# A change to a kernel

A Trainium2 kernel in Tile for eight cores. Each change is traced through the code before it is run; then its result is given, and at the end why.

## The inputs

From the reference program:

~~~python
kernel_name = 'mk_flamingo_gated_d2_seqx_r8_c36bc8'
~~~

The reference program's inputs, by name, type and shape, before any split over the cores:

~~~text
x: bfloat16 [8, 56, 128]
ctx_1024: bfloat16 [8, 1500, 128]
g_xattn: bfloat16 [2]
g_ffn: bfloat16 [2]
L0_xattn_Wq: bfloat16 [128, 128]
L0_xattn_bq: bfloat16 [128]
L0_xattn_Wk: bfloat16 [128, 128]
L0_xattn_bk: bfloat16 [128]
L0_xattn_Wv: bfloat16 [128, 128]
L0_xattn_bv: bfloat16 [128]
L0_xattn_Wo: bfloat16 [128, 128]
L0_xattn_bo: bfloat16 [128]
L0_ffn_Wr: bfloat16 [128, 8]
L0_ffn_W1: bfloat16 [8, 128, 512]
L0_ffn_b1: bfloat16 [8, 512]
L0_ffn_W2: bfloat16 [8, 512, 128]
L0_ffn_b2: bfloat16 [8, 128]
L1_xattn_Wk: bfloat16 [128, 128]
L1_xattn_Wv: bfloat16 [128, 128]
L1_xattn_bv: bfloat16 [128]
L1_xattn_Wq: bfloat16 [128, 128]
L1_xattn_bq: bfloat16 [128]
L1_xattn_Wo: bfloat16 [128, 128]
L1_xattn_bo: bfloat16 [128]
L1_ffn_w1: bfloat16 [512, 128]
L1_ffn_conv_w: bfloat16 [512, 1, 3]
L1_ffn_conv_b: bfloat16 [512]
L1_ffn_w2: bfloat16 [128, 512]
~~~

## The kernel

This version passes the check below.

~~~python
import numpy as np
import ml_dtypes
import concourse.bass as bass
import concourse.tile as tile
from concourse import mybir
F32 = mybir.dt.float32
BF = mybir.dt.bfloat16
F16 = mybir.dt.float16
ALU = mybir.AluOpType
ACT = mybir.ActivationFunctionType
AX = mybir.AxisListType
S = 56
D = 128
H = 16
E = 8
NT = 12
KT = 125
NK = 1500
EPS = 1e-5
MAGIC = 12582912.0
LNEXP = "natural_log_exp_and_others"
def input_shard_spec():
    b = ("core_a", "core_b", "hbm")
    return {"x": (b, None, None), "ctx_1024": (b, None, None)}
def kernel(tc, ins, outs):
    nc = tc.nc
    V, A, G, T = nc.vector, nc.scalar, nc.gpsimd, nc.tensor
    out = outs[0]
    p = np.arange(128)
    cb = np.zeros((128, 128 + 448), np.float32)
    cb[:, 0:128] = np.arange(128)[None, :]
    diag = np.full((128, E, S), 99.0, np.float32)
    for t in range(S):
        diag[t, :, t] = np.arange(E)
    cb[:, 128:] = diag.reshape(128, -1)
    const_b = nc.inline_tensor(cb.astype(ml_dtypes.bfloat16), "const_b")
    with (
        tc.sbuf_pool(name="w", bufs=1) as wp,
        tc.sbuf_pool(name="s", bufs=1) as sp,
        tc.psum_pool(name="pacc", bufs=1) as pacc,
        tc.psum_pool(name="pm", bufs=3, reuse_waits="tile") as pm,
    ):
        kept = {}
        sfx = [""]
        def W(name, shape, dt=BF):
            if name not in kept:
                kept[name] = wp.tile(shape, dt, name=name)
            return kept[name]
        def st(name, shape, dt=F32):
            return sp.tile(shape, dt, name=name + sfx[0])
        def mps(name, shape, dt=F32):
            return pm.tile(shape, dt, name=name, tag="m")
        psc_cm = tc.psum_pool(name="psc", bufs=2)
        psc = psc_cm.__enter__()
        sched = tc.manual_schedule()
        sched.__enter__()
        x_sb = W("x_sb", [S, D])
        ctx = W("ctx", [KT, NT, D])
        ctx_d = ins["ctx_1024"][0].rearrange("(p t) d -> p t d", t=NT)
        wq, wk, wv, wo = (W("w" + n, [D, D]) for n in "qkvo")
        cB = W("cB", [128, 576])
        dma = nc.sync.dma_start
        dma(out=x_sb[:], in_=ins["x"][0])
        dma(out=ctx[:, 0:2, :], in_=ctx_d[:, 0:2, :])
        dma(out=wk[:], in_=ins["L0_xattn_Wk"][:, :])
        dma(out=wq[:], in_=ins["L0_xattn_Wq"][:, :])
        dma(out=ctx[:, 2:6, :], in_=ctx_d[:, 2:6, :])
        dma(out=wv[:], in_=ins["L0_xattn_Wv"][:, :])
        dma(out=ctx[:, 6:12, :], in_=ctx_d[:, 6:12, :])
        dma(out=wo[:], in_=ins["L0_xattn_Wo"][:, :])
        wr = W("wr", [D, E])
        dma(out=wr[:], in_=ins["L0_ffn_Wr"][:, :])
        lwk, lwv, lwq, lwo = (W("l" + n, [D, D]) for n in ("wk", "wv", "wq", "wo"))
        f1 = W("f1", [128, 4, D])
        f2 = W("f2", [D, 512])
        cw = W("cw", [128, 4, 3])
        dma(out=f1[:], in_=ins["L1_ffn_w1"].rearrange("(p c) d -> p c d", c=4))
        dma(out=f2[:], in_=ins["L1_ffn_w2"][:, :])
        dma(out=cw[:], in_=ins["L1_ffn_conv_w"].rearrange("(p c) o k -> p c (o k)", c=4))
        for t_, k_ in ((lwk, "Wk"), (lwq, "Wq"), (lwo, "Wo"), (lwv, "Wv")):
            dma(out=t_[:], in_=ins["L1_xattn_" + k_][:, :])
        dma(out=cB[:], in_=const_b[:, :])
        w1 = W("w1", [D, E, 512])
        w2 = W("w2", [128, E, 4, D])
        w1d = ins["L0_ffn_W1"].rearrange("e d f -> d e f")
        w2d = ins["L0_ffn_W2"].rearrange("e (p c) d -> p e c d", c=4)
        for i in range(2):
            dma(out=w1[:, 4 * i:4 * i + 4], in_=w1d[:, 4 * i:4 * i + 4])
        for i in range(4):
            dma(out=w2[:, 2 * i:2 * i + 2], in_=w2d[:, 2 * i:2 * i + 2])
        row_list = [
            ("bq", "L0_xattn_bq", 128), ("gx", "g_xattn", 2), ("gf", "g_ffn", 2), ("bv", "L0_xattn_bv", 128),
            ("bo", "L0_xattn_bo", 128), ("bv1", "L1_xattn_bv", 128), ("bq1", "L1_xattn_bq", 128),
            ("bo1", "L1_xattn_bo", 128), ("cvb", "L1_ffn_conv_b", 512),
        ]
        rows = W("rows", [1, sum(n for _, _, n in row_list)])
        ro = {}
        off = 0
        for nm_, key, n in row_list:
            ro[nm_] = (off, n, key)
            off += n
        def row(nm_):
            o, n, _ = ro[nm_]
            return rows[0:1, o:o + n]
        def load_row(nm_, eng=G):
            eng.dma_start(out=row(nm_), in_=ins[ro[nm_][2]][:].unsqueeze(0))
        ones_b = W("ones_b", [128, 128])
        V.memset(ones_b[:], 1.0)
        zero_b = W("zero_b", [128, 128])
        V.memset(zero_b[:], 0.0)
        bank = pacc.tile([128, 512], F32, name="bank")
        def warm(*ns, into=bank):
            for n in ns:
                T.matmul(into[:, 256:256 + n], zero_b[:], ones_b[:, 0:1].to_broadcast([128, n]), start=True, stop=True,
                         skip_group_check=True)
        warm(*([256] * 10))
        epsc = W("epsc", [128, 1], F32)
        V.memset(epsc[:], EPS)
        ctxT = W("ctxT", [D, 1504])
        V.memset(ctxT[:, NK:1504], 0.0)
        kT = W("kT", [D, 1504])
        V.memset(kT[:, NK:1504], 0.0)
        vvX = W("vvX", [KT, NT, 272])
        onX = W("onX", [KT, 56])
        V.memset(vvX[:].bitcast(F32), 0.0)
        V.memset(onX[:], 0.0)
        V.memset(onX[:, 24:32], 1.0)
        idb_t = W("idb", [128, 128])
        G.affine_select(out=idb_t[:], in_=ones_b[:], pattern=[[-1, 128]], compare_op=ALU.is_equal,
                        fill=0.0, base=0, channel_multiplier=1)
        idb = idb_t[:]
        load_row("bq")
        hm0 = W("hm0", [128, H])
        G.affine_select(out=hm0[:], in_=ones_b[:, 0:H], pattern=[[-8, H]],
                        compare_op=ALU.is_ge, fill=0.0, base=0, channel_multiplier=1)
        hm1 = W("hm1", [128, H])
        G.affine_select(out=hm1[:], in_=hm0[:], pattern=[[8, H]],
                        compare_op=ALU.is_ge, fill=0.0, base=7, channel_multiplier=-1)
        hmask = W("hmask", [128, 8, S])
        for hh in range(2):
            G.tensor_copy(hmask[64 * hh:64 * hh + 64],
                          hm1[64 * hh:64 * hh + 64, 8 * hh:8 * hh + 8].unsqueeze(2).to_broadcast([64, 8, S]))
        for nm_ in ("gx", "gf", "bv", "bv1", "bq1", "bo"):
            load_row(nm_)
        for nm_ in ("bo1", "cvb"):
            load_row(nm_)
        idf_t = W("idf", [128, 128], F32)
        G.tensor_copy(idf_t[:], idb)
        idf = idf_t[:]
        ones_f = W("ones_f", [128, 128], F32)
        G.memset(ones_f[:], 1.0)
        b1 = W("b1", [128, 512])
        b2 = W("b2", [128, D])
        G.memset(b1[:], 0.0)
        G.memset(b2[:], 0.0)
        G.dma_start(out=b1[0:E, :], in_=ins["L0_ffn_b1"][:, :])
        G.dma_start(out=b2[0:E, :], in_=ins["L0_ffn_b2"][:, :])
        cmat = W("cmat", [128, 128])
        G.tensor_scalar(cmat[:], idb, -1.0 / D, None, ALU.add)
        oh = W("oh", [S, 128])
        G.memset(oh[:], 0.0)
        ohs = W("ohs", [S, 128])
        G.memset(ohs[:], 0.0)
        idh = W("idh", [S, S], F16)
        G.tensor_copy(idh[:], idb[0:S, 0:S])
        xqT = W("xqT", [D, 58], BF)
        G.memset(xqT[:], 0.0)
        xc3 = W("xc3", [S, 129], F32)
        G.memset(xc3[:, 128:129], float(1e-5 * np.sqrt(EPS)))
        am2 = W("am2", [S, 3], F32)
        G.memset(am2[:, 2:3], 1e-5)
        m15 = W("m15", [128, 1], F32)
        G.memset(m15[:], -1536.0)
        p15 = W("p15", [128, 1], F32)
        G.memset(p15[:], 1536.0)
        cvb = W("cvb_r", [1, 4, 128])
        G.tensor_copy(cvb[:], row("cvb").rearrange("o (p c) -> o c p", c=4))
        A.preload_act_table_set(LNEXP)
        def rstd(name, src, scale):
            l = st(name + "_ln", [S, 1])
            A.activation(l[:], src, ACT.Ln, bias=epsc[0:S], scale=scale)
            r = st(name + "_r", [S, 1])
            A.activation(r[:], l[:], ACT.Exp, scale=-0.5)
            return r
        def stats(name, ap):
            b6 = st(name + "_b6", [S, 6])
            V.bn_stats(b6[:], ap)
            mv = st(name + "_mv", [S, 2])
            V.bn_aggr(mv[:], b6[:])
            return mv
        CK = [(0, 2), (2, 4), (6, 4), (10, 2)]
        def ctx_t(c):
            t0, n = CK[c]
            cps = mps("ctxT_ps", [128, 4, 128], BF)
            for j in range(n):
                T.transpose(cps[:, j, 0:KT], ctx[:, t0 + j, :], idb[0:KT, 0:KT])
            return cps
        def ctx_ev(c, cps, cp):
            t0, n = CK[c]
            cp(ctxT[:, KT * t0:KT * (t0 + n)].rearrange("p (j k) -> p j k", j=n), cps[:, 0:n, 0:KT])
        def k_proj(c):
            t0, n = CK[c]
            kps = mps("k_ps", [128, 500])
            T.matmul(kps[:, 0:KT * n], wk[:], ctxT[:, KT * t0:KT * (t0 + n)], start=True, stop=True)
            return kps
        def k_ev(c, kps, cp):
            t0, n = CK[c]
            cp(kT[:, KT * t0:KT * (t0 + n)], kps[:, 0:KT * n])
        def v_proj(c):
            t0, n = CK[c]
            vps = mps("v_ps", [128, 4, 128])
            for j in range(n):
                t = t0 + j
                T.matmul(vps[:, j, :], ctxT[:, KT * t:KT * t + 128], wv[:], start=True, stop=True)
            dst = vvX[:, t0:t0 + n, 0:256].rearrange("p t (w y) -> p t w y", y=32)[:, :, :, 0:16]
            V.tensor_copy(dst, vps[0:KT, 0:n, :].rearrange("p t (w y) -> p t w y", y=16))
        mv = stats("l1", x_sb[:])
        r0 = rstd("l1", mv[:, 1:2], 1.0)
        cps = ctx_t(0)
        ctx_ev(0, cps, A.copy)
        warm(256, 256, 128)
        xh = st("xh", [S, D], BF)
        V.tensor_scalar_sub(xh[:], x_sb[:], mv[:, 0:1])
        Dr0 = st("Dr0", [S, S], BF)
        V.tensor_scalar_mul(Dr0[:], idb[0:S, 0:S], r0[:])
        xhT_ps = mps("xhT_ps", [128, S])
        T.matmul(xhT_ps[:], xh[:], Dr0[:], start=True, stop=True)
        kps = k_proj(0)
        k_ev(0, kps, A.copy)
        xhT = st("xhT", [D, S], BF)
        V.tensor_copy(xhT[:], xhT_ps[:])
        qT_ps = mps("qT_ps", [128, S])
        T.matmul(qT_ps[:], row("bq"), ones_b[0:1, 0:S], start=True, stop=False)
        T.matmul(qT_ps[:], wq[:], xhT[:], start=False, stop=True)
        qblk = st("qblk", [D, 8, S], BF)
        V.tensor_tensor(qblk[:], qT_ps[:].unsqueeze(1).to_broadcast([D, 8, S]), hmask[:], op=ALU.mult)
        cps = ctx_t(1)
        ctx_ev(1, cps, A.copy)
        cps = ctx_t(2)
        ctx_ev(2, cps, V.tensor_copy)
        sc_t = {}
        pT_t = {}
        acc = bank[:, 0:2 * S].rearrange("p (w s) -> p w s", w=2)
        den = bank[:, 2 * S:3 * S]
        SC0 = float(1.0 / np.sqrt(8.0))
        def scores(t):
            sc = psc.tile([128, 2, 512], F32, name="sc", tag="sc")
            n = KT if t == 1 else 128
            for hh in range(2):
                T.matmul(sc[0:n, hh, 0:448], kT[64 * hh:64 * hh + 64, KT * t:KT * t + n], qblk[64 * hh:64 * hh + 64],
                         start=True, stop=True, tile_position=(64 * hh, 0))
            sc_t[t] = sc
        def expo(t, split=False):
            pT = wp.tile([KT, H * S], BF, name="pT", tag="pT", bufs=5)
            if split:
                for hh in range(2):
                    A.activation(pT[:, 448 * hh:448 * hh + 448], sc_t[t][0:KT, hh, 0:448], ACT.Exp, scale=SC0)
            else:
                A.activation(pT[:].rearrange("p (a b) -> p a b", a=2), sc_t[t][0:KT, :, 0:448], ACT.Exp, scale=SC0)
            pT_t[t] = pT
        def pv(t):
            pT = pT_t[t]
            for g in range(2):
                for j in range(4):
                    h = 4 * j + 2 * g
                    T.matmul(acc[32 * j:32 * j + 32], vvX[:, t, 64 * j + 16 * g:64 * j + 16 * g + 32],
                             pT[:, S * h:S * h + 2 * S], start=(t == 0 and g == 0), stop=(t == NT - 1 and g == 1),
                             tile_position=(0, 32 * j), skip_group_check=True)
            for i in range(4):
                for j in range(4):
                    h = 4 * j + i
                    T.matmul(den[32 * j:32 * j + 32], onX[:, 24 - 8 * i:56 - 8 * i], pT[:, S * h:S * h + S],
                             start=False, stop=(t == NT - 1 and i == 3), tile_position=(0, 32 * j),
                             skip_group_check=True)
        scores(0)
        expo(0)
        kps = k_proj(1)
        k_ev(1, kps, V.tensor_copy)
        scores(1)
        expo(1)
        v_proj(0)
        cps = ctx_t(3)
        ctx_ev(3, cps, V.tensor_copy)
        def f0():
            kps = k_proj(2)
            k_ev(2, kps, V.tensor_copy)
        def f0b():
            v_proj(1)
        def f1_():
            kps = k_proj(3)
            k_ev(3, kps, V.tensor_copy)
        def f1b():
            v_proj(2)
        def f1c():
            v_proj(3)
            V.tensor_scalar(ajunk[:], f1[:].rearrange("p c d -> p (c d)"), 0.0, None, ALU.max, ALU.add,
                            accum_out=asum[:, 0:1])
            V.tensor_scalar(ajunk[:], f2[:], 0.0, None, ALU.max, ALU.add, accum_out=asum[:, 1:2])
        ajunk = W("ajunk", [128, 512])
        asum = W("asum", [128, 2], F32)
        tg = W("tg", [128, 4], F32)
        bc2 = W("bc2", [128, 3])
        bvb = W("bvb", [128, 2, S])
        woX = W("woX", [D, 2, 256])
        par = W("par", [128, 2], F32)
        wst = W("wst", [D, 6], F32)
        wst2 = W("wst2", [D, 2], F32)
        def f2_():
            ws_ps = mps("ws_ps", [128, 2])
            for i in range(2):
                for c in range(4):
                    lw = f1[:, c, :] if i == 0 else f2[:, 128 * c:128 * c + 128]
                    T.matmul(ws_ps[:, i:i + 1], lw, ones_b[:, 0:1], start=(c == 0), stop=(c == 3))
            V.scalar_tensor_tensor(asum[:], asum[:], 2.0, ws_ps[:], ALU.mult, ALU.subtract)
        def f2b():
            tg_ps = mps("tg_ps", [128, 4])
            o = ro["gx"][0]
            T.matmul(tg_ps[:], ones_b[0:1, :], rows[0:1, o:o + 4], start=True, stop=True)
            A.activation(tg[:], tg_ps[:], ACT.Exp, scale=2.0)
            bc2_ps = mps("bc2_ps", [128, 3])
            for i, n_ in enumerate(("bv", "bv1", "bq1")):
                T.matmul(bc2_ps[:, i:i + 1], row(n_), ones_b[0:1, 0:1], start=True, stop=True)
            V.tensor_copy(bc2[:], bc2_ps[:])
            V.tensor_scalar_add(tg[:], tg[:], 1.0)
            V.tensor_copy(bvb[:], bc2[:, 0:2].unsqueeze(2).to_broadcast([128, 2, S]))
            V.reciprocal(tg[:], tg[:])
            V.bn_stats(wst[:], wo[:])
            V.tensor_scalar(tg[:], tg[:], -2.0, 1.0, ALU.mult, ALU.add)
            V.bn_aggr(wst2[:], wst[:])
            V.tensor_reduce(par[:], hm1[:].rearrange("p (a b) -> p b a", b=2), AX.X, ALU.add)
            for i in range(2):
                G.tensor_scalar(woX[:, i, 0:128], wo[:], par[:, i:i + 1], None, ALU.mult)
            for i in range(2):
                G.tensor_scalar(woX[:, i, 128:256], wo[:], wst2[:, 0:1], par[:, i:i + 1], ALU.subtract, ALU.mult)
        am = W("am", [128, 2], F32)
        ws = W("ws", [128, 2], F32)
        xr = W("xr", [S, 2, D], F32)
        wrc = W("wrc", [D, E], F32)
        def f3_():
            c0_ps = mps("c0_ps", [S, 128])
            T.matmul(c0_ps[:], bvb[:, 0, :], wo[:], start=True, stop=False)
            T.matmul(c0_ps[:], ones_b[0:1, 0:S], row("bo"), start=False, stop=True)
            wrs_ps = mps("wrs_ps", [128, E])
            T.matmul(wrs_ps[:], ones_b[:], wr[:], start=True, stop=True)
            V.scalar_tensor_tensor(xr[:, 0, :], c0_ps[:], tg[0:S, 0:1], x_sb[:], ALU.mult, ALU.add)
            V.scalar_tensor_tensor(wrc[:], wrs_ps[:], -1.0 / D, wr[:], ALU.mult, ALU.add)
        def f3b():
            am_ps = mps("am_ps", [128, 2])
            T.matmul(am_ps[:], ones_f[:], asum[:], start=True, stop=True)
            V.tensor_scalar(am[:], am_ps[:], 1.0 / 65536.0, 1e-5, ALU.mult, ALU.max)
            V.reciprocal(ws[:], am[:])
        t1a, t1b, t1 = (W("t1" + n, [128, 512]) for n in ("a", "b", ""))
        t2a, t2b, t2 = (W("t2" + n, [128, 512]) for n in ("a", "b", ""))
        cwf = W("cwf", [128, 4, 3], F32)
        tks = [W("tk%d" % k, [128, 4, D]) for k in range(3)]
        f1v = f1[:].rearrange("p c d -> p (c d)")
        def tap(k):
            G.tensor_tensor(tks[k][:], t1[:].rearrange("p (c d) -> p c d", c=4),
                            cwf[:, :, k:k + 1].to_broadcast([128, 4, D]), op=ALU.mult)
        xrT = W("xrT", [D, S], F32)
        bqk = W("bqk", [D, S])
        fsc = W("fsc", [128, 1], F32)
        def f4_():
            xrT_ps = mps("xrT_ps", [128, S])
            T.transpose(xrT_ps[:], xr[:, 0, :], idf[0:S, 0:S])
            V.tensor_copy(xrT[:], xrT_ps[:])
            xmv = stats("xr", xr[:, 0, :])
            V.tensor_scalar_sub(xr[:, 1, :], xr[:, 0, :], xmv[:, 0:1])
        for n, fs in enumerate(((f0, f0b), (f1_, f1b), (f1c, f2b), (f2_,), (f3_,))):
            scores(2 * n + 2)
            expo(2 * n + 2)
            for f in fs:
                f()
            scores(2 * n + 3)
            expo(2 * n + 3)
            if n == 4:
                f3b()
                f4_()
            pv(2 * n)
            pv(2 * n + 1)
        pv(10)
        pv(11)
        psc_cm.__exit__(None, None, None)
        pt_cm = tc.psum_pool(name="pt", bufs=4, reuse_waits="tile")
        pt = pt_cm.__enter__()
        def tps(name, shape, dt=F32):
            return pt.tile(shape, dt, name=name, tag="t")
        flag = []
        tot = W("tot", [1, 1], mybir.dt.int32)
        xo = W("xo", [S, D])
        def neg_max_row(name, mx3, n):
            mx = st(name + "_m", [n, 1], BF)
            V.tensor_reduce(mx[:], mx3[:], AX.X, ALU.max)
            r_ps = bank[0:1, 384:384 + n]
            T.matmul(r_ps, mx[:], idb[0:n, 0:n], start=True, stop=True)
            r = st(name, [1, n], BF)
            V.tensor_scalar_mul(r[:], r_ps, -1.0)
            return r[:]
        Mb = W("Mb", [D, D])
        Mc = W("Mc", [D, D])
        lwoT = W("lwoT", [D, 256])
        Nb = W("Nb", [D, 256])
        c1 = W("c1", [S, D], F32)
        def tail(safe):
            if not safe:
                G.tensor_scalar(t2a[:], f2[:], ws[:, 1:2], 0.5, ALU.mult, ALU.is_gt)
            rec = st("rec", [128, S])
            V.reciprocal(rec[:], den)
            if not safe:
                cl0 = st("cl0", [128, S])
                ok0 = st("ok0", [128, S], BF)
            nm = st("nm", [128, 2, S], BF)
            V.tensor_tensor(nm[:], acc, rec[:].unsqueeze(1).to_broadcast([128, 2, S]), op=ALU.mult)
            if not safe:
                V.tensor_scalar(t1a[:], f1v, ws[:, 0:1], 0.5, ALU.mult, ALU.is_gt)
            wps = {}
            def w1k_t(k):
                wps[k] = mps("w1k_ps", [128, 4, 128], BF)
                for c in range(4):
                    T.transpose(wps[k][:, c, :], tks[k][:, c, :], idb)
            def w1k_build(k):
                w1k_t(k)
                V.tensor_copy(w1k[:, k], wps[k][:])
            w1k = W("w1k", [D, 3, 4, 128])
            if not safe:
                M_ps = mps("M_ps", [128, 128])
                T.matmul(M_ps[:], lwq[:], lwk[:], start=True, stop=True)
                A.copy(Mb[:], M_ps[:])
                woT_ps = mps("woT_ps", [128, 256])
                T.matmul(woT_ps[:, 0:128], lwo[:], idb, start=True, stop=True)
                T.matmul(woT_ps[:, 128:256], lwo[:], cmat[:], start=True, stop=True)
                wt = tps("wt", [128, 512])
                warm(256, 256, 256, into=wt)
                A.copy(lwoT[:], woT_ps[:])
                Mc_ps = mps("Mc_ps", [128, 128])
                T.matmul(Mc_ps[:], cmat[:], Mb[:], start=True, stop=True)
                A.copy(Mc[:], Mc_ps[:])
                N_ps = mps("N_ps", [128, 256])
                T.matmul(N_ps[:], lwv[:], lwoT[:], start=True, stop=True)
                A.activation(Nb[:], N_ps[:], ACT.Copy, scale=tg[:, 1:2])
                warm(128, into=wt)
            x1T_ps = tps("x1T_ps", [128, S])
            for i in range(2):
                T.matmul(x1T_ps[:], woX[:, i, 0:128], nm[:, i], start=(i == 0), stop=(i == 1))
            x1_ps = tps("x1_ps", [S, 128])
            for i in range(2):
                T.matmul(x1_ps[:], nm[:, i], woX[:, i, 128:256], start=(i == 0), stop=(i == 1))
            if not safe:
                warm(256, 256, into=wt)
            x1T = st("x1T", [D, S])
            V.scalar_tensor_tensor(x1T[:], x1T_ps[:], tg[:, 0:1], xrT[:], ALU.mult, ALU.add)
            xc1 = st("xc1", [S, D])
            V.scalar_tensor_tensor(xc1[:], x1_ps[:], tg[0:S, 0:1], xr[:, 1, :], ALU.mult, ALU.add)
            rl_ps = tps("rl_ps", [S, E])
            T.matmul(rl_ps[:], x1T[:], wrc[:], start=True, stop=True)
            if not safe:
                c1_ps = tps("c1_ps", [S, 128])
                T.matmul(c1_ps[:], bvb[:, 1, :], lwoT[:, 0:128], start=True, stop=False)
                T.matmul(c1_ps[:], ones_b[0:1, 0:S], row("bo1"), start=False, stop=True)
                bqk_ps = mps("bqk_ps", [128, 1])
                T.matmul(bqk_ps[:], lwk[:], bc2[:, 2:3], start=True, stop=True)
            warm(*([256] * 6))
            sq = st("sq", [S, D])
            ss1 = st("ss1", [S, 1])
            A.activation(sq[:], xc1[:], ACT.Square, accum_out=ss1[:])
            r1 = rstd("l2", ss1[:], 1.0 / D)
            m8 = st("m8", [S, 8])
            V.max(m8[:], rl_ps[:])
            ix = st("ix", [S, 8], mybir.dt.uint32)
            V.max_index(ix[:], m8[:], rl_ps[:])
            z0 = st("z0", [S, E])
            V.tensor_scalar_sub(z0[:], rl_ps[:], m8[:, 0:1])
            ixf = st("ixf", [S, 1])
            V.tensor_copy(ixf[:], ix[:, 0:1])
            xh1 = st("xh1", [S, D], BF)
            A.activation(xh1[:], xc1[:], ACT.Copy, scale=r1[:])
            ex = st("ex", [S, E])
            esum = st("esum", [S, 1])
            A.activation(ex[:], z0[:], ACT.Exp, scale=r1[:], accum_out=esum[:])
            A.preload_act_table(ACT.Gelu)
            G.tensor_scalar(oh[:, 0:E], cB[0:S, 0:E], ixf[:], None, ALU.is_equal)
            B1 = st("B1", [S, E, S], BF)
            xm_ps = [tps("xm_ps%d" % g, [128, 4, S]) for g in range(2)]
            xm = st("xm", [D, E, S], BF)
            for g in range(2):
                V.tensor_scalar(B1[:, 4 * g:4 * g + 4].rearrange("p e t -> p (e t)"), cB[0:S, 128 + 224 * g:352 + 224 * g],
                                ixf[:], None, ALU.is_equal)
                T.matmul(xm_ps[g][:], xh1[:], B1[:, 4 * g:4 * g + 4], start=True, stop=True)
            if not safe:
                V.tensor_scalar(t1b[:], f1v, ws[:, 0:1], -0.5, ALU.mult, ALU.is_lt)
                V.tensor_copy(bqk[:], bqk_ps[:].to_broadcast([D, S]))
                G.tensor_tensor(t1[:], t1a[:], t1b[:], op=ALU.subtract)
                G.tensor_scalar(cwf[:], cw[:], am[:, 0:1], 1.0 / 127.0, ALU.mult, ALU.mult)
            oT_ps = tps("oT_ps", [128, S])
            T.matmul(oT_ps[:], oh[:], idb[0:S, 0:S], start=True, stop=True)
            x2T_ps = mps("x2T_ps", [128, S])
            T.matmul(x2T_ps[:], idf, x1T[:], start=True, stop=False)
            warm(*([256] * 2))
            oT = st("oT", [128, 2, S], BF)
            sr = st("sr", [S, 1])
            srB = st("srB", [S, 128], BF)
            V.tensor_copy(xm[:, 0:4], xm_ps[0][:])
            V.reciprocal(sr[:], esum[:])
            V.tensor_copy(xm[:, 4:8], xm_ps[1][:])
            V.tensor_copy(oT[:, 0, :], oT_ps[:])
            V.tensor_scalar(srB[:], ones_b[0:S, :], sr[:], tg[0:S, 2:3], ALU.mult, ALU.mult)
            G.tensor_scalar(ohs[:, 0:E], oh[:, 0:E], sr[:], tg[0:S, 2:3], ALU.mult, ALU.mult)
            if not safe:
                for k in range(3):
                    tap(k)
                G.tensor_tensor(fsc[:], am[:, 1:2], tg[:, 3:4], op=ALU.mult)
                G.tensor_scalar(t2b[:], f2[:], ws[:, 1:2], -0.5, ALU.mult, ALU.is_lt)
                G.tensor_scalar(cl0[:], rec[:], 1e-25, 1e25, ALU.max, ALU.min)
                G.tensor_tensor(cl0[:], cl0[:], rec[:], op=ALU.subtract)
                G.tensor_scalar(ok0[:], cl0[:], 0.0, None, ALU.is_equal)
                G.tensor_tensor(t2[:], t2a[:], t2b[:], op=ALU.subtract)
            w1v = w1[:].rearrange("d e (p c) -> d e c p", c=4)
            b1v = b1[:].rearrange("e (p c) -> e c p", c=4)
            mk = st("mk", [128, E, S], BF)
            hg = st("hg", [128, 4, S], BF)
            hm = st("hm", [128, 4, E, S], BF)
            h_ps = {}
            def w1_mm(c):
                h_ps[c] = tps("h_ps", [128, S])
                for e in range(E):
                    T.matmul(h_ps[c][:], w1v[:, e, c, :], xm[:, e, :], start=(e == 0), stop=False)
                T.matmul(h_ps[c][:], b1v[:, c, :], oT[:, 0, :], start=False, stop=True)
                A.activation(hg[:, c, :], h_ps[c][:], ACT.Gelu)
            w1_mm(0)
            mk_ps = [mps("mk_ps%d" % g, [128, 4, S]) for g in range(2)]
            for g in range(2):
                T.matmul(mk_ps[g][:], srB[:], B1[:, 4 * g:4 * g + 4], start=True, stop=True)
            V.tensor_copy(mk[:, 0:4], mk_ps[0][:])
            A.copy(mk[:, 4:8], mk_ps[1][:])
            w1_mm(1)
            if not safe:
                A.activation(c1[:], c1_ps[:], ACT.Copy, scale=tg[0:S, 1:2])
            w1_mm(2)
            def w2_hm(c):
                V.tensor_tensor(hm[:, c], hg[:, c, :].unsqueeze(1).to_broadcast([128, E, S]), mk[:], op=ALU.mult)
            def w2_mm(c):
                for e in range(E):
                    T.matmul(x2T_ps[:], w2[:, e, c, :], hm[:, c, e, :], start=False, stop=(c == 3 and e == E - 1))
            w2_hm(0)
            w2_hm(1)
            w1_mm(3)
            oT1_ps = tps("oT1_ps", [128, S])
            T.matmul(oT1_ps[:], ohs[:], idb[0:S, 0:S], start=True, stop=True)
            A.copy(oT[:, 1, :], oT1_ps[:])
            A.preload_act_table_set(LNEXP)
            w2_hm(2)
            w2_hm(3)
            w2_mm(0)
            w2_mm(1)
            T.matmul(x2T_ps[:], b2[:], oT[:, 1, :], start=False, stop=False)
            w2_mm(2)
            w2_mm(3)
            s1 = [] if safe else [tps("s1_%d" % g, [128, 4, S]) for g in range(3)]
            def s1_pre(g):
                for j in range(4):
                    t = 4 * g + j
                    T.matmul(s1[g][:, j, :], ctxT[:, KT * t:KT * t + 128], bqk[:], start=(j == 0), stop=False,
                             skip_group_check=True)
            x2Tb = st("x2Tb", [D, S], BF)
            V.tensor_copy(x2Tb[:], x2T_ps[:])
            x2T = st("x2T", [D, S])
            V.tensor_copy(x2T[:], x2T_ps[:])
            xcT_ps = tps("xcT_ps", [128, S])
            x2_ps = mps("x2_ps", [S, 128])
            T.matmul(xcT_ps[:], cmat[:], x2Tb[:], start=True, stop=True)
            q1_ps = mps("q1_ps", [128, S])
            T.matmul(q1_ps[:], Mc[:], x2Tb[:], start=True, stop=True)
            T.transpose(x2_ps[:], x2T[:], idf)
            sqT = st("sqT", [D, S], BF)
            A.activation(sqT[:], xcT_ps[:], ACT.Square)
            if not safe:
                s1_pre(0)
                w1k_t(0)
            ss2_ps = tps("ss2_ps", [128, S])
            T.matmul(ss2_ps[:], ones_b[:], sqT[:], start=True, stop=True)
            if not safe:
                s1_pre(1)
                s1_pre(2)
                w1k_t(1)
            warm(256, 256)
            lnT = st("lnT", [D, S])
            A.activation(lnT[:], ss2_ps[:], ACT.Ln, bias=epsc[:], scale=1.0 / D)
            r2b = st("r2b", [D, S])
            A.activation(r2b[:], lnT[:], ACT.Exp, scale=-0.5)
            x2r = st("x2r", [S, 2, D])
            V.tensor_tensor(x2r[:, 0, :], x2_ps[:], c1[:], op=ALU.add)
            b6 = st("x2r_b6", [S, 6])
            V.bn_stats(b6[:], x2r[:, 0, :])
            if not safe:
                V.tensor_copy(w1k[:, 0], wps[0][:])
            qT1 = st("qT1", [D, S], BF)
            V.tensor_tensor(qT1[:], q1_ps[:], r2b[:], op=ALU.mult)
            mv2b = st("x2r_mv", [S, 2])
            V.bn_aggr(mv2b[:], b6[:])
            V.tensor_scalar_sub(x2r[:, 1, :], x2r[:, 0, :], mv2b[:, 0:1])
            p1 = st("p1", [KT, NT, S], BF)
            if safe:
                mx1 = st("mx1", [S, 3])
                for c in range(3):
                    m_ps = tps("m1_ps", [S, 500])
                    T.matmul(m_ps[:], bqk[:], ctxT[:, 500 * c:500 * c + 500], start=True, stop=False)
                    T.matmul(m_ps[:], qT1[:], ctxT[:, 500 * c:500 * c + 500], start=False, stop=True)
                    V.tensor_reduce(mx1[:, c:c + 1], m_ps[:], AX.X, ALU.max)
                nr1 = neg_max_row("nr1", mx1, S)
                for g in range(3):
                    s1.append(tps("s1_%d" % g, [128, 4, S]))
                    s1_pre(g)
            for g in range(3):
                for j in range(4):
                    t = 4 * g + j
                    T.matmul(s1[g][:, j, :], ctxT[:, KT * t:KT * t + 128], qT1[:], start=False, stop=not safe,
                             skip_group_check=True)
                    if safe:
                        T.matmul(s1[g][:, j, :], ones_b[0:1, :], nr1, start=False, stop=True, skip_group_check=True)
                A.activation(p1[:, 4 * g:4 * g + 4, :], s1[g][0:KT], ACT.Exp, scale=float(1.0 / np.sqrt(128.0)))
            if not safe:
                V.tensor_copy(w1k[:, 1], wps[1][:])
                w1k_build(2)
            u_ps = bank[:, 192:192 + S]
            d_ps = mps("d_ps", [S, 1])
            for t in range(NT):
                T.matmul(u_ps, ctx[:, t, :], p1[:, t, :], start=(t == 0), stop=(t == NT - 1))
            for t in range(NT):
                T.matmul(d_ps[:], p1[:, t, :], ones_b[0:KT, 0:1], start=(t == 0), stop=(t == NT - 1))
            ub = st("ub", [D, S], BF)
            V.tensor_copy(ub[:], u_ps)
            y_ps = tps("y_ps", [S, 256])
            T.matmul(y_ps[:], ub[:], Nb[:], start=True, stop=True)
            rd = st("rd", [S, 1])
            V.reciprocal(rd[:], d_ps[:])
            if not safe:
                cl1 = st("cl1", [S, 1])
                G.tensor_scalar(cl1[:], rd[:], 1e-25, 1e25, ALU.max, ALU.min)
                ok1 = st("ok1", [S, 1], BF)
                G.tensor_tensor(cl1[:], cl1[:], rd[:], op=ALU.subtract)
                G.tensor_scalar(ok1[:], cl1[:], 0.0, None, ALU.is_equal)
                cnt_ps = mps("cnt_ps", [S, 1])
                T.matmul(cnt_ps[:], ok0[:], ones_b[:, 0:1], start=True, stop=True)
                cnt = st("cnt", [S, 1], BF)
            w2T = W("w2T", [128, 4, D])
            f_ps = [tps("f_ps%d" % hh, [S, 256]) for hh in range(2)]
            for hh in range(2):
                T.matmul(f_ps[hh][:], ones_b[0:1, 0:S], cvb[:, 2 * hh:2 * hh + 2].rearrange("o c p -> o (c p)"),
                         start=True, stop=False)
            V.scalar_tensor_tensor(xc3[:, 0:128], y_ps[:, 128:256], rd[:], x2r[:, 1, :], ALU.mult, ALU.add)
            warm(*([256] * 5))
            if not safe:
                w2ps = mps("w2T_ps", [128, 4, 128], BF)
                for c in range(4):
                    T.transpose(w2ps[:, c, :], t2[:].rearrange("p (a c) -> p a c", c=4)[:, :, c], idb)
            amx = st("amx", [S, 1])
            V.tensor_reduce(amx[:], xc3[:], AX.X, ALU.max, apply_absolute_value=True)
            if not safe:
                V.tensor_copy(cnt[:], cnt_ps[:])
            ss3 = st("ss3", [S, 1])
            A.activation(sq[:], xc3[:, 0:128], ACT.Square, accum_out=ss3[:])
            r3 = rstd("l4", ss3[:], 1.0 / D)
            ic3 = st("ic3", [S, 1])
            V.reciprocal(ic3[:], amx[:])
            Da = st("Da", [S, S])
            V.tensor_scalar(Da[:], idb[0:S, 0:S], amx[:], None, ALU.mult)
            q0 = st("q0", [S, D])
            V.tensor_scalar(q0[:], xc3[:, 0:128], ic3[:], 127.0, ALU.mult, ALU.mult)
            q1b = st("q1b", [S, D], BF)
            V.tensor_scalar(q1b[:], q0[:], MAGIC, -MAGIC, ALU.add, ALU.add)
            Dq = st("Dq", [S, S], BF)
            A.activation(Dq[:], Da[:], ACT.Copy, scale=r3[:])
            A.preload_act_table(ACT.Silu)
            if not safe:
                tot_ps = mps("tot_ps", [1, 1])
                T.matmul(tot_ps[:], cnt[:], ones_b[0:S, 0:1], start=True, stop=False)
                T.matmul(tot_ps[:], ok1[:], ones_b[0:S, 0:1], start=False, stop=True)
                V.tensor_copy(tot[:], tot_ps[:])
            xq_ps = mps("xq_ps", [128, S])
            T.matmul(xq_ps[:], q1b[:], Dq[:], start=True, stop=True)
            V.tensor_copy(xqT[:, 1:57], xq_ps[:])
            sl = st("sl", [S, 512])
            for hh in range(2):
                for k in range(3):
                    T.matmul(f_ps[hh][:], xqT[:, k:k + S], w1k[:, k, 2 * hh:2 * hh + 2].rearrange("d c p -> d (c p)"),
                             start=False, stop=(k == 2))
                A.activation(sl[:, 256 * hh:256 * hh + 256], f_ps[hh][:], ACT.Silu)
            x3 = st("x3", [S, D])
            if not safe:
                V.tensor_copy(w2T[:], w2ps[:])
            V.scalar_tensor_tensor(x3[:], y_ps[:, 0:128], rd[:], x2r[:, 0, :], ALU.mult, ALU.add)
            if not safe:
                flag.append(nc.values_load(tot[0:1, 0:1], min_val=0, max_val=128 * S + S))
            warm(*([256] * 4))
            for hh in range(2):
                V.tensor_reduce(am2[:, hh:hh + 1], sl[:, 256 * hh:256 * hh + 256], AX.X, ALU.max, apply_absolute_value=True)
            cc4 = st("cc4", [S, 1])
            am2j = st("am2j", [S, 3])
            V.tensor_scalar(am2j[:], am2[:], 1.0 / 127.0, None, ALU.mult, ALU.max, accum_out=cc4[:])
            ic4 = st("ic4", [S, 1])
            V.reciprocal(ic4[:], cc4[:])
            q2 = st("q2", [S, 4, 128], F16)
            q2T = st("q2T", [128, 4, S], BF)
            V.tensor_scalar(q2[:, 0:2].rearrange("s c p -> s (c p)"), sl[:, 0:256], ic4[:], 1536.0, ALU.mult, ALU.add)
            V.tensor_scalar(q2[:, 2], sl[:, 256:384], ic4[:], 1536.0, ALU.mult, ALU.add)
            A.activation(q2[:, 3], sl[:, 384:512], ACT.Identity, bias=p15[0:S], scale=ic4[:])
            q2T_ps = [mps("q2T_ps%d" % hh, [128, 2, S], F16) for hh in range(2)]
            for hh in range(2):
                for c in range(2):
                    T.transpose(q2T_ps[hh][:, c, :], q2[:, 2 * hh + c, :], idh[:])
            A.activation(q2T[:, 0:2], q2T_ps[0][:], ACT.Identity, bias=m15[:])
            V.tensor_scalar_add(q2T[:, 2:4], q2T_ps[1][:], -1536.0)
            osc = st("osc", [S, 1])
            V.tensor_scalar_mul(osc[:], cc4[:], fsc[0:S])
            y2_ps = tps("y2_ps", [S, 128])
            for c in range(4):
                T.matmul(y2_ps[:], q2T[:, c, :], w2T[:, c, :], start=(c == 0), stop=(c == 3))
            V.scalar_tensor_tensor(xo[:], y2_ps[:], osc[:], x3[:], ALU.mult, ALU.add)
        tail(False)
        def shifted_attention():
            nr = st("nr0", [1, 2, 8, S], BF)
            for g in range(8):
                r = 64 * (g // 4)
                jj = 2 * (g % 4)
                mx = st("mx0_%d" % g, [112, 3])
                for c in range(3):
                    m_ps = tps("m0_ps", [112, 500])
                    T.matmul(m_ps[:], qblk[r:r + 64, jj:jj + 2, :].rearrange("p a s -> p (a s)"),
                             kT[r:r + 64, 500 * c:500 * c + 500], start=True, stop=True, tile_position=(r, 0))
                    V.tensor_reduce(mx[:, c:c + 1], m_ps[:], AX.X, ALU.max)
                row_ = neg_max_row("nr0_%d" % g, mx, 112)
                V.tensor_copy(nr[:, g // 4, jj:jj + 2, :].rearrange("p a s -> p (a s)"), row_)
            for t in range(NT):
                pT = wp.tile([KT, H * S], BF, name="pT", tag="pT", bufs=5)
                for hh in range(2):
                    sc = tps("scs", [128, 448])
                    T.matmul(sc[:], kT[64 * hh:64 * hh + 64, KT * t:KT * t + 128], qblk[64 * hh:64 * hh + 64],
                             start=True, stop=False, tile_position=(64 * hh, 0))
                    T.matmul(sc[:], ones_b[0:1, :], nr[:, hh].rearrange("p a s -> p (a s)"), start=False, stop=True)
                    A.activation(pT[:, 448 * hh:448 * hh + 448], sc[0:KT], ACT.Exp, scale=SC0)
                pT_t[t] = pT
                pv(t)
        with tc.If(flag[0] < 128 * S + S):
            sfx[0] = "_s"
            A.preload_act_table_set(LNEXP)
            shifted_attention()
            tail(True)
        pt_cm.__exit__(None, None, None)
        sched.__exit__(None, None, None)
        every = W("every", [S // 2, 8, 2, D])
        with tc.collective(replica_groups=[list(range(8))], shared_outs=[every[:]], sems=1) as cc:
            (recv,) = cc.sems
            cc.remote_dma_broadcast_einops(every[:], xo[:], remote_sem=recv, repeat="R (p a) f -> S p R a f", sizes={"a": 2})
            cc.wait_inc(recv, 16, acquire=[every[:]])
        nc.sync.dma_start(out=out.rearrange("b (p a) d -> p b a d", a=2), in_=every[:])
~~~

## The check

Each version is built for the chip and then run in the instruction-level simulator with its race detector on. The run must end, and the outputs must be finite and agree with the reference within bounds. A version can fail by a data race, a semaphore race, a deadlock, NaN or inf, wrong values, a read of memory that it has not written, or a refusal by the build. The simulator fills memory that was never written with NaN and refuses most reads of bytes that still belong to an earlier tile. Tile gives a tile its slot at its first write; tiles of one tag take their slots in the order in which the code first writes them, while other ready work may be reordered; a deadlock over slots is found when the kernel is built.

## Change 1, to the kernel above

~~~diff
--- before.py
+++ after.py
@@ -451,6 +451,8 @@
             V.scalar_tensor_tensor(x1T[:], x1T_ps[:], tg[:, 0:1], xrT[:], ALU.mult, ALU.add)
             xc1 = st("xc1", [S, D])
             V.scalar_tensor_tensor(xc1[:], x1_ps[:], tg[0:S, 0:1], xr[:, 1, :], ALU.mult, ALU.add)
+            if not safe:
+                V.tensor_scalar(t1b[:], f1v, ws[:, 0:1], -0.5, ALU.mult, ALU.is_lt)
             rl_ps = tps("rl_ps", [S, E])
             T.matmul(rl_ps[:], x1T[:], wrc[:], start=True, stop=True)
             if not safe:
@@ -472,8 +474,6 @@
             V.tensor_scalar_sub(z0[:], rl_ps[:], m8[:, 0:1])
             ixf = st("ixf", [S, 1])
             V.tensor_copy(ixf[:], ix[:, 0:1])
-            xh1 = st("xh1", [S, D], BF)
-            A.activation(xh1[:], xc1[:], ACT.Copy, scale=r1[:])
             ex = st("ex", [S, E])
             esum = st("esum", [S, 1])
             A.activation(ex[:], z0[:], ACT.Exp, scale=r1[:], accum_out=esum[:])
@@ -482,14 +482,15 @@
             B1 = st("B1", [S, E, S], BF)
             xm_ps = [tps("xm_ps%d" % g, [128, 4, S]) for g in range(2)]
             xm = st("xm", [D, E, S], BF)
+            xh1 = st("xh1", [S, D], BF)
             for g in range(2):
                 V.tensor_scalar(B1[:, 4 * g:4 * g + 4].rearrange("p e t -> p (e t)"), cB[0:S, 128 + 224 * g:352 + 224 * g],
                                 ixf[:], None, ALU.is_equal)
+                if g == 0:
+                    V.tensor_scalar_mul(xh1[:], xc1[:], r1[:])
                 T.matmul(xm_ps[g][:], xh1[:], B1[:, 4 * g:4 * g + 4], start=True, stop=True)
             if not safe:
-                V.tensor_scalar(t1b[:], f1v, ws[:, 0:1], -0.5, ALU.mult, ALU.is_lt)
                 V.tensor_copy(bqk[:], bqk_ps[:].to_broadcast([D, S]))
-                G.tensor_tensor(t1[:], t1a[:], t1b[:], op=ALU.subtract)
                 G.tensor_scalar(cwf[:], cw[:], am[:, 0:1], 1.0 / 127.0, ALU.mult, ALU.mult)
             oT_ps = tps("oT_ps", [128, S])
             T.matmul(oT_ps[:], oh[:], idb[0:S, 0:S], start=True, stop=True)
@@ -499,39 +500,39 @@
             oT = st("oT", [128, 2, S], BF)
             sr = st("sr", [S, 1])
             srB = st("srB", [S, 128], BF)
+            V.reciprocal(sr[:], esum[:])
             V.tensor_copy(xm[:, 0:4], xm_ps[0][:])
-            V.reciprocal(sr[:], esum[:])
             V.tensor_copy(xm[:, 4:8], xm_ps[1][:])
             V.tensor_copy(oT[:, 0, :], oT_ps[:])
-            V.tensor_scalar(srB[:], ones_b[0:S, :], sr[:], tg[0:S, 2:3], ALU.mult, ALU.mult)
+            G.tensor_scalar(srB[:], ones_b[0:S, :], sr[:], tg[0:S, 2:3], ALU.mult, ALU.mult)
             G.tensor_scalar(ohs[:, 0:E], oh[:, 0:E], sr[:], tg[0:S, 2:3], ALU.mult, ALU.mult)
             if not safe:
+                G.tensor_tensor(t1[:], t1a[:], t1b[:], op=ALU.subtract)
                 for k in range(3):
                     tap(k)
                 G.tensor_tensor(fsc[:], am[:, 1:2], tg[:, 3:4], op=ALU.mult)
-                G.tensor_scalar(t2b[:], f2[:], ws[:, 1:2], -0.5, ALU.mult, ALU.is_lt)
                 G.tensor_scalar(cl0[:], rec[:], 1e-25, 1e25, ALU.max, ALU.min)
                 G.tensor_tensor(cl0[:], cl0[:], rec[:], op=ALU.subtract)
                 G.tensor_scalar(ok0[:], cl0[:], 0.0, None, ALU.is_equal)
-                G.tensor_tensor(t2[:], t2a[:], t2b[:], op=ALU.subtract)
             w1v = w1[:].rearrange("d e (p c) -> d e c p", c=4)
             b1v = b1[:].rearrange("e (p c) -> e c p", c=4)
             mk = st("mk", [128, E, S], BF)
             hg = st("hg", [128, 4, S], BF)
             hm = st("hm", [128, 4, E, S], BF)
             h_ps = {}
+            mk_ps = [mps("mk_ps%d" % g, [128, 4, S]) for g in range(2)]
             def w1_mm(c):
                 h_ps[c] = tps("h_ps", [128, S])
                 for e in range(E):
+                    if c == 0 and e == 4:
+                        for g in range(2):
+                            T.matmul(mk_ps[g][:], srB[:], B1[:, 4 * g:4 * g + 4], start=True, stop=True)
+                        A.copy(mk[:, 4:8], mk_ps[1][:])
                     T.matmul(h_ps[c][:], w1v[:, e, c, :], xm[:, e, :], start=(e == 0), stop=False)
                 T.matmul(h_ps[c][:], b1v[:, c, :], oT[:, 0, :], start=False, stop=True)
                 A.activation(hg[:, c, :], h_ps[c][:], ACT.Gelu)
             w1_mm(0)
-            mk_ps = [mps("mk_ps%d" % g, [128, 4, S]) for g in range(2)]
-            for g in range(2):
-                T.matmul(mk_ps[g][:], srB[:], B1[:, 4 * g:4 * g + 4], start=True, stop=True)
             V.tensor_copy(mk[:, 0:4], mk_ps[0][:])
-            A.copy(mk[:, 4:8], mk_ps[1][:])
             w1_mm(1)
             if not safe:
                 A.activation(c1[:], c1_ps[:], ACT.Copy, scale=tg[0:S, 1:2])
@@ -565,6 +566,9 @@
             V.tensor_copy(x2Tb[:], x2T_ps[:])
             x2T = st("x2T", [D, S])
             V.tensor_copy(x2T[:], x2T_ps[:])
+            if not safe:
+                V.tensor_scalar(t2b[:], f2[:], ws[:, 1:2], -0.5, ALU.mult, ALU.is_lt)
+                G.tensor_tensor(t2[:], t2a[:], t2b[:], op=ALU.subtract)
             xcT_ps = tps("xcT_ps", [128, S])
             x2_ps = mps("x2_ps", [S, 128])
             T.matmul(xcT_ps[:], cmat[:], x2Tb[:], start=True, stop=True)
~~~

### Trace

1. Hunks in order.
   - H1: under `not safe`, `t1b` (SBUF) is written on V just after `xc1`, reading `f1v` and `ws`.
   - H2: the A write of `xh1` is removed.
   - H3: `xh1` is allocated beside `xm` and written on V by `tensor_scalar_mul` between the two B1 halves; the old `t1b` write and the G write of `t1` leave this place.
   - H4: `reciprocal(sr)` goes ahead of the first `xm` copy; `srB` moves from V to G; the `t1` subtraction now stands before the taps; `t2b` and `t2` leave; `mk_ps` (tag "m") is allocated before `w1_mm`, and its two matmuls and the A copy of `mk[:, 4:8]` sit inside `w1_mm` at c == 0, e == 4.
   - H5: `t2b` on V (formerly G) and `t2` on G come after the `x2T` copy.

2. H1: are the operands of `t1b` written by then? `f1v` comes from the early DMA. `ws` is written in `f3b` by `V.reciprocal(ws[:], am[:])`, called at n == 4, before the tail. The slot is the `wp` tile named `t1b`, and its reader is the G subtraction, later in the code. The same operation with the same scalars ran on V before. Neighbours on V are `xc1` and `V.max` on `rl_ps`; neither touches `t1b`. The move adds no wait on a later result.

3. H2 and H3: who writes `xh1` before its first read? The loop runs as follows.
   - g = 0: V writes `B1[:, 0:4]`, V writes `xh1` from `xc1` and `r1`, then PE multiplies `xh1` by `B1[:, 0:4]`.
   - g = 1: V writes `B1[:, 4:8]`, PE uses the same `xh1`.
   The write precedes both reads. `xc1` is [56,128] fp32 in SBUF, `r1` is [56,1] fp32, and the output is bf16, the form already used for `Dr0`. The Trainium skill's vector page permits a per-partition [P,1] scalar operand and computes in fp32, so the value is the same product rounded to bf16. `r1` comes from A by Square, Ln and Exp, and none of these needs V beyond `xc1`. That same-engine dependency through `xc1` and the cross-engine one through `r1` are tracked by tile accesses, so waits are generated.

4. Does removing `xh1` from A take away an ordering that something used? A's remaining sequence is Square, Ln, Exp, `ex`, then the Gelu preload. `ex` reads `z0` and `r1` only. Nothing read the A copy except PE, which now depends on V.

5. H4, slots of tag "t" (4 buffers): first writes run `wt, x1T, x1, rl, c1, xm0, xm1, oT, h0`. When `h0` is first written, `c1, xm0, xm1, oT` may all be live, so PE waits for a release. Could the swapped reciprocal block that release? V does `reciprocal(sr)`, then copies `xm0`. The reciprocal waits on `esum`, made by A from `z0` and `r1`; `z0` stands earlier on V and `r1` earlier on A. No PE work past `rl_ps` is needed, so V reaches `tensor_copy(xm[:, 0:4])`, which frees `xm0` for `h0`. The copies of `xm1` and `oT` follow and free slots for `h1` and `h2`. `oT_ps` itself needs `oh` from G, which needs only `ixf`. The chain ends.

6. Slots of tag "m" (3 buffers): the first writes before are `M, woT, Mc, N, bqk, x2T`; then `mk0, mk1`. The earlier `mps` call is only an allocation; the slot comes at the first write at e == 4. The A copies of M, woT, Mc and N stand early. `bqk_ps` is read by `V.tensor_copy(bqk[:] ...)` before the `xm` copies. At least two slots are free or come free without PE. Afterwards `mk0` is released by V after `w1_mm(0)` in the code and `mk1` by A inside it; the next "m" tiles, `q1_ps` and `x2_ps`, come much later.

7. Running `w1_mm(0)`: e = 0 to 3 accumulate in `h_ps[0]` with start at e = 0; at e = 4 the two mask matmuls write the `mk_ps` banks with start=True, then e = 4 to 7 and the bias matmul continue. Does start=True in the middle break the open group? The Trainium skill's PSUM page says the clear covers the one 2 KiB bank holding the output. Each PSUM tile is padded to a bank, so `h_ps[0]` is in another bank and its bits stay set. For c = 1 to 3 the branch is not entered, so `mk_ps` is written once per tail.

8. Is there a cycle around `srB`? PE at e = 4 waits on G's `srB`. G's queue before it is `oh`, `cwf`, then `srB`, which waits on `sr` from V, made before the `xm` copies. `ohs` and the `t1` subtraction follow. Nothing on that path waits on e = 4. A's copy of `mk1` waits on PE and precedes Gelu of `h0`; PE does not need A to finish group 0. V's `mk0` copy follows those matmuls and feeds `w2_hm`. No loop exists.

9. Is `srB` legal on GpSimd? All operands (`ones_b`, `sr`, `tg`) are in SBUF, and its neighbour `ohs` takes the same two fp32 scalars. PSUM access by GpSimd does not arise. `mk0` and `mk1` are read by different engines in different banks.

10. `t1` before taps: `t1a` and `t1b` are on V earlier, `t1` on G, then taps read `t1` and `cwf` on G. All are written under those names first. The Trainium skill warns that consecutive Pool instructions do not synchronise the cores; here each core reads its own partitions, and tile dependencies add waits.

11. H5: does `t2` arrive before its reader? `t2a` was written at the start of the tail on G; `t2b` on V reads `f2` and `ws`; `t2` on G follows. The reader, `T.transpose(w2ps[:, c, :], t2...)`, comes later in the code. G's later work is `cl1`, so nothing is held behind it wrongly.

12. The safe tail: `t1`, `t2` and the taps stay under `not safe`, while `srB`, `xh1` and `mk` are unconditional with suffixed names. `mk_ps` lies in scope for `w1_mm` there too.

13. Weighing: no step reached a failure. The riskiest new access is the mask matmul inside the open `h_ps[0]` group; the separate bank and the `sr` to `srB` chain free of PE close it. The forecast is a pass.

Verdict before the run: it passes the check (chance of passing: 92 in 100).

### Result

The version passed the check.

## Why change 1 passed

A near version read memory that it had not written, or went out of bounds:

~~~text
concourse.bass_interp.WorkerFailure: Worker process crashed during simulation: 1 (exit code 1), 2 (exit code 1), 3 (exit code 1), 4 (exit code 1), 5 (exit code 1), 6 (exit code 1), 7 (exit code 1), 8 (exit code 1)
Worker 1 raised RuntimeError: Attempt to read data for sbuf tensor t2b_308 (id: 76) accessed memory that's uninitialized
(The other workers' errors are in this exception's `raised`, and on stderr.)
~~~

From that version to this one:

~~~diff
--- before.py
+++ after.py
@@ -515,5 +515,4 @@
                 G.tensor_tensor(cl0[:], cl0[:], rec[:], op=ALU.subtract)
                 G.tensor_scalar(ok0[:], cl0[:], 0.0, None, ALU.is_equal)
-                G.tensor_tensor(t2[:], t2a[:], t2b[:], op=ALU.subtract)
             w1v = w1[:].rearrange("d e (p c) -> d e c p", c=4)
             b1v = b1[:].rearrange("e (p c) -> e c p", c=4)
@@ -570,4 +569,5 @@
             if not safe:
                 V.tensor_scalar(t2b[:], f2[:], ws[:, 1:2], -0.5, ALU.mult, ALU.is_lt)
+                G.tensor_tensor(t2[:], t2a[:], t2b[:], op=ALU.subtract)
             xcT_ps = tps("xcT_ps", [128, S])
             x2_ps = mps("x2_ps", [S, 128])
~~~

The change moves the write of `t2b` from G, where it stood just before `cl0`, to V after the `x2T` copy. Its reader had to move too. Here `V.tensor_scalar(t2b[:], f2[:], ws[:, 1:2], -0.5, ALU.mult, ALU.is_lt)` stands directly before `G.tensor_tensor(t2[:], t2a[:], t2b[:], op=ALU.subtract)`, so the write is recorded first and the read on the other engine depends on it. The transposes that read `t2` come later still, after `y_ps`.

The near version left that subtraction behind `ok0`, before `w1_mm(0)`, while the write of `t2b` was already in its new place. Its message names `t2b_308` as uninitialized, and the subtraction is the one reader of `t2b` in the code. The two hunks between the versions move only that line.

The rule comes from the code and the message: in straight code, Tile by itself makes a read depend on a write only if the write precedes the read in the code, and a read whose write stands later meets unwritten bytes, as here, or bytes that still belong to an earlier tile.

The same check clears the sister move: `t1b` is written after `xc1`, `t1` is formed just before the taps, and `t1a` is written earlier. The mask matmuls inside `w1_mm(0)` use PSUM tiles of their own, so their start=True leaves the bits of `h_ps[0]` alone, by the Trainium skill's PSUM page.

On a chip. No chip run of this version is shown, and a pass in the simulator leaves that open.

The trace in hindsight. Step 11 decided it: it puts `t2b` on V before `t2` on G and the transposes after, which is the order the near version lacked.

Step 5 is false in "No PE work past `rl_ps` is needed": `V.tensor_copy(bqk[:], bqk_ps[:].to_broadcast([D, S]))` stands before `V.reciprocal(sr[:], esum[:])` on V and needs the `bqk_ps` matmul, which follows `rl_ps` and the two `c1_ps` matmuls on PE. That matmul still precedes the `xm_ps` matmuls, so no cycle forms. Step 13 leans on the same slip in "the `sr` to `srB` chain free of PE": `sr` waits on V behind that copy, and so on PE. Step 3's "the form already used for `Dr0`" holds for the scalar and the output only, since the input of `Dr0` is the bf16 `idb`.

Step 13 ranked the mask matmul as riskiest; the near run shows the `t2b` order breaking. The pass settles the slot and cycle doubts of steps 5, 6 and 8 for the build and simulator.

To carry over. When a write is moved later in the code or to another engine, find every reader of that tile and check that each still stands after the write in program order.
